# Projection phase moved into the attention phase's block, sharing its PSUM banks, with the attention's first loads issued beside the projection

A Trainium2 kernel in raw Bass, reviewed for correctness before it was run.

## The reference

~~~python
import numpy as np
import jax
import jax.numpy as jnp
def _softmax(x, axis=-1):
    return jax.nn.softmax(x, axis=axis)
def _gelu(x):
    return jax.nn.gelu(x, approximate=True)
def _silu(x):
    return jax.nn.silu(x)
def _sigmoid(x):
    return jax.nn.sigmoid(x)
def _layernorm(x, axis=-1, eps=1e-05):
    m = jnp.mean(x, axis=axis, keepdims=True)
    v = jnp.var(x, axis=axis, keepdims=True)
    return (x - m) / jnp.sqrt(v + eps)
def _scatter_add(tgt, idx, src, axis=0):
    return tgt.at[idx].add(src)
def _segment_sum(src, seg, n):
    return jax.ops.segment_sum(src, seg, n)
kernel_name = 'mk_seq_postln_d1_jaxref_r4_3c2fb0'
def setup_inputs(seed: int=0):
    np.random.seed(seed)
    _w = jnp.asarray
    def _L0_attn_setup():
        import jax, jax.numpy as jnp
        import numpy as np
        import math
        B, T, C = (2, 512, 256)
        H = 16
        D = C // H
        def alibi_slopes(n_heads):
            start = 2.0 ** (-2.0 ** (-(math.log2(n_heads) - 3)))
            return jnp.asarray([start * start ** i for i in range(n_heads)], dtype=jnp.float32)
        key = jax.random.key(seed)
        ks = jax.random.split(key, 6)
        x = jax.random.normal(ks[0], (B, T, C), dtype=jnp.float32)
        W_attn = jax.random.normal(ks[1], (C, 3 * C), dtype=jnp.float32) * 0.02
        b_attn = jnp.zeros((3 * C,), dtype=jnp.float32)
        W_proj = jax.random.normal(ks[2], (C, C), dtype=jnp.float32) * 0.02
        b_proj = jnp.zeros((C,), dtype=jnp.float32)
        temperature = jnp.ones((1,), dtype=jnp.float32) * 2.0
        return {'x': x, 'W_attn': W_attn, 'b_attn': b_attn, 'W_proj': W_proj, 'b_proj': b_proj, 'temperature': temperature}
    _L0_attn_in = _L0_attn_setup()
    def _L0_ffn_setup():
        import jax, jax.numpy as jnp
        import numpy as np
        EPS = 1e-05
        @jax.custom_vjp
        def ste_quantize(w):
            scale = jnp.maximum(jnp.mean(jnp.abs(w)), EPS)
            return jnp.clip(jnp.round(w / scale), -1.0, 1.0)
        def _ste_fwd(w):
            return (ste_quantize(w), None)
        def _ste_bwd(_, g):
            return (g,)
        ste_quantize.defvjp(_ste_fwd, _ste_bwd)
        key = jax.random.key(seed)
        k1, k2 = jax.random.split(key)
        x = jax.random.normal(k1, (8, 2048, 256), dtype=jnp.float32)
        weight = jax.random.normal(k2, (256, 256), dtype=jnp.float32) * 0.02
        return {'x': x, 'weight': weight}
    _L0_ffn_in = _L0_ffn_setup()
    _d = {'L0_attn_x': _L0_attn_in['x'], 'L0_attn_W_attn': _L0_attn_in['W_attn'], 'L0_attn_b_attn': _L0_attn_in['b_attn'], 'L0_attn_W_proj': _L0_attn_in['W_proj'], 'L0_attn_b_proj': _L0_attn_in['b_proj'], 'L0_attn_temperature': _L0_attn_in['temperature'], 'L0_ffn_weight': _L0_ffn_in['weight']}
    _x0 = _d['L0_attn_x']
    _d['L0_attn_x'] = jax.random.normal(jax.random.fold_in(jax.random.key(seed), 1), (4, 2048, 256), dtype=_x0.dtype)
    del _x0
    return _d
def reference(L0_attn_x, L0_attn_W_attn, L0_attn_b_attn, L0_attn_W_proj, L0_attn_b_proj, L0_attn_temperature, L0_ffn_weight):
    def _L0_attn_ref(x, W_attn, b_attn, W_proj, b_proj, temperature):
        import jax, jax.numpy as jnp
        import numpy as np
        import math
        B, T, C = (2, 512, 256)
        H = 16
        D = C // H
        def alibi_slopes(n_heads):
            start = 2.0 ** (-2.0 ** (-(math.log2(n_heads) - 3)))
            return jnp.asarray([start * start ** i for i in range(n_heads)], dtype=jnp.float32)
        Bc, Tc, Cc = x.shape
        qkv = x @ W_attn + b_attn
        q, k, v = jnp.split(qkv, 3, axis=-1)
        q = q.reshape(Bc, Tc, H, D)
        k = k.reshape(Bc, Tc, H, D)
        v = v.reshape(Bc, Tc, H, D)
        scale = 1.0 / math.sqrt(D)
        att = jnp.einsum('bqhd,bkhd->bhqk', q, k) * scale
        att = att / temperature
        pos = jnp.arange(Tc, dtype=jnp.float32)
        rel = pos[None, :] - pos[:, None]
        slopes = alibi_slopes(H)
        bias = slopes[:, None, None] * rel[None, :, :]
        causal = pos[None, :] <= pos[:, None]
        bias = jnp.where(causal[None, :, :], bias, -jnp.inf)
        att = att + bias[None, :, :, :]
        w = jax.nn.softmax(att, axis=-1)
        y = jnp.einsum('bhqk,bkhd->bqhd', w, v).reshape(Bc, Tc, Cc)
        return y @ W_proj + b_proj
    def _L0_ffn_ref(x, weight):
        import jax, jax.numpy as jnp
        import numpy as np
        EPS = 1e-05
        @jax.custom_vjp
        def ste_quantize(w):
            scale = jnp.maximum(jnp.mean(jnp.abs(w)), EPS)
            return jnp.clip(jnp.round(w / scale), -1.0, 1.0)
        def _ste_fwd(w):
            return (ste_quantize(w), None)
        def _ste_bwd(_, g):
            return (g,)
        ste_quantize.defvjp(_ste_fwd, _ste_bwd)
        w_ternary = ste_quantize(weight)
        scale = jnp.maximum(jnp.mean(jnp.abs(weight)), EPS)
        return jnp.einsum('bsi,oi->bso', x, w_ternary * scale)
    x = L0_attn_x
    x = _layernorm(x + _L0_attn_ref(x, L0_attn_W_attn, L0_attn_b_attn, L0_attn_W_proj, L0_attn_b_proj, L0_attn_temperature), axis=-1)
    x = _layernorm(x + _L0_ffn_ref(x, L0_ffn_weight), axis=-1)
    return x
_drawn_inputs = setup_inputs
def setup_inputs(seed=0):
    import zlib
    import numpy as np
    out = dict(_drawn_inputs(seed))
    spreads = {'L0_attn_b_attn': (0.0, 0.1), 'L0_attn_b_proj': (0.0, 0.1)}
    factors = {}
    for name, (base, spread) in spreads.items():
        noise = np.random.default_rng([zlib.crc32(name.encode()), seed]).standard_normal(out[name].shape)
        drawn = base * np.exp(spread * noise) if base else spread * noise
        out[name] = jnp.asarray(drawn.astype(out[name].dtype))
    for name, factor in factors.items():
        out[name] = (out[name] * factor).astype(out[name].dtype)
    return out
~~~

## The kernel before

This version passed the check below.

Parts that the change does not touch are left out, as marked.

~~~python
from contextlib import ExitStack
import numpy as np
import concourse.bass as bass
from concourse import mybir
F32 = mybir.dt.float32
BF16 = mybir.dt.bfloat16
ALU = mybir.AluOpType
ACT = mybir.ActivationFunctionType
AX = mybir.AxisListType
P = 128
B, T, C, H = 4, 2048, 256, 16
D = C // H
HG = 4
ITERS = B * H // HG
CH = 512
NG = T // CH
BLK = CH // P
NT = T // P
KC = C // P
PARTS = 3
Q_STACK, K_STACK = (0, 1, 1, 2, 0, 0), (1, 0, 1, 0, 0, 2)
PAIRS = list(zip(Q_STACK, K_STACK))
Q_STORED, K_STORED = (0, 1, 2), (1, 0, 2)
Q_RUNS = ((0, 0, 2), (2, 1, 2), (4, 0, 1), (5, 0, 1))
K_RUNS = ((0, 0, 2), (2, 0, 2), (4, 1, 2))
# ... lines 26 to 28 left out
STACK_DMAS = len(Q_RUNS) + len(K_RUNS) + 1
ALIBI_ROW = len(PAIRS) * D
ALIBI_ROWS = PARTS * NG
MAX_ROW = ALIBI_ROW + ALIBI_ROWS
ROWS = MAX_ROW + PARTS
NEG = -1.0e30
EPS = 1e-5
OUT_ROWS = 2 * D
VW = HG * OUT_ROWS
def constants(bf16):
# ... lines 39 to 50 left out
    alibi = np.tile(np.concatenate(alibi), (1, B, 1))
# ... lines 52 to 63 left out
ORDER = list(reversed(range(NG)))
STEPS = [(g, n, step) for g in ORDER for n, step in enumerate(pass2_tiles(g))]
TILES = sum(len(step) for _, _, step in STEPS)
STEPS_OF = {g: len(pass2_tiles(g)) for g in ORDER}
LAST_TILE = {g: sum(len(step) for gg, _, step in STEPS if ORDER.index(gg) <= ORDER.index(g)) - 1 for g in ORDER}
STRIPS = [(g, s, j, BLK * g + t) for g in ORDER for s in reversed(range(g + 1)) for j in range(HG) for t in range(BLK)]
# ... lines 70 to 79 left out
TURN_AFTER = 4
FIRST_ITEMS = pass1_items()
LAST_ITEMS = [("turn", 0)]
ITEMS = FIRST_ITEMS[:TURN_AFTER] + LAST_ITEMS + FIRST_ITEMS[TURN_AFTER:]
SCORE_SLOTS, PROB_SLOTS, STRIP_SLOTS = 2, 4, 3
OUT_BUFS = 2
BESIDE_PV, BESIDE_COLUMN = 900, 0.417
def place_items(items):
# ... lines 88 to 100 left out
    for k, (g, nth, step) in enumerate(STEPS):
        for tile in step:
            for j, i, q0, cols, at in tile:
                now += 3 + BESIDE_COLUMN * (cols + (P if i >= BLK * g else 0))
                fill()
        now += BESIDE_PV * sum(piece[3] for tile in step for piece in tile) / (HG * CH)
        fill()
    placed[-1] += len(items) - taken
    return placed
class Work:
    def __init__(self, nc, ctx):
        self.nc, self.ctx = nc, ctx
    def sb(self, name, shape, dtype=F32):
        return self.ctx.enter_context(self.nc.sbuf_tensor(name, shape, dtype))
    def psum(self, name, shape, dtype=F32):
        return self.ctx.enter_context(self.nc.psum_tensor(name, shape, dtype))
    def sem(self, name):
        return self.ctx.enter_context(self.nc.semaphore(name))
    def sems(self, name, n):
        return [self.sem(f"{name}{i}") for i in range(n)]
def row_to_all(vector, n):
    return vector.rearrange("(a n) -> a n", a=1).broadcast_to([P, n])
def build_project(nc, keep, io, scr, w_ternary):
    with ExitStack() as ctx:
        m = Work(nc, ctx)
        w = m.sb("w_attn", [P, KC, 3 * C])
        b_qk = m.sb("b_qk", [P, 2 * KC])
        b_v = m.sb("b_v", [P, C])
        temp = m.sb("temp", [P, 1])
        temp_inv = m.sb("temp_inv", [P, 1])
        scale = m.sb("scale", [P, 1])
        b_q = m.sb("b_q_scaled", [P, KC])
        w_ffn = m.sb("w_ffn", [P, KC, C])
        ones = m.sb("ones", [P, P])
        abs_sum = m.sb("abs_sum", [P, 1])
        w_scale = m.sb("w_scale", [P, 1])
        half = m.sb("half_scale", [P, 2])
        below = m.sb("below", [P, KC, C])
        above = m.sb("above", [P, KC, C])
        xt = m.sb("xt", [P, 2, KC, CH])
        full = m.sb("full", [P, 4, CH])
        rest = m.sb("rest", [P, 2, CH])
        parts = m.sb("parts", [P, 2, PARTS, 4, CH], BF16)
        vx = m.sb("vx", [P, 2, HG, BLK, VW])
        p_qk = [m.psum(f"p_qk{o}", [P, CH]) for o in range(4)]
        p_v = [m.psum(f"p_v{h}", [P, 2, C]) for h in range(2)]
        p_sum = m.psum("p_sum", [P, 1])
        w_in, ffn_in = keep.sem("w_loaded"), keep.sem("ffn_weight_loaded")
        xt_in = keep.sems("xt_loaded", 2)
        ones_ready = keep.sem("ones_ready")
        abs_ready, total_ready = keep.sem("abs_sum_ready"), keep.sem("total_ready")
        prep = keep.sem("preparation_steps")
        qk_ready, qk_free = keep.sems("qk_sums_ready", 4), keep.sems("qk_bank_free", 4)
        v_ready, v_free = keep.sems("v_sums_ready", 2), keep.sems("v_bank_free", 2)
        full_ready = keep.sem("full_ready")
        rest_ready, part2_ready = keep.sem("rest_ready"), keep.sem("part2_ready")
        parts_ready = keep.sems("parts_ready", 4)
        stored = keep.sems("scratch_stored", 2)
        STORES = 5
        place = lambda o, part: (Q_STORED if o < KC else K_STORED).index(part)
        block = ctx.enter_context(nc.Block())
        def load_xt(sp, n, u):
            sp.dma_start(xt[:, u], io["x_t"].rearrange("(k p) t -> p k t", p=P)[:, :, bass.ds(n * CH, CH)]).then_inc(xt_in[u], 16)
        @block.sync
        def _(sp):
            for u in range(2):
                sp.sem_inc(stored[u], 16 * STORES)
            sp.dma_start(w[:], io["w_attn"].rearrange("(k p) n -> p k n", p=P)).then_inc(w_in, 16)
            for u in range(2):
                load_xt(sp, u, u)
            sp.dma_start(b_qk[:], io["b_qk"]).then_inc(w_in, 16)
            sp.dma_start(b_v[:], row_to_all(io["b_v"], C)).then_inc(w_in, 16)
            sp.dma_start(temp[:], row_to_all(io["temperature"], 1)).then_inc(w_in, 16)
            sp.dma_start(w_ffn[:], io["w_ffn_t"].rearrange("(k p) n -> p k n", p=P)).then_inc(ffn_in, 16)
            def batch(b, last):
                for c in range(NG):
                    u = c % 2
                    for o in range(4):
                        sp.wait_ge(parts_ready[o], b * NG + c + 1 + 1)
                        half = slice((o % KC) * D // KC, (o % KC + 1) * D // KC)
                        dst = (scr["q"] if o < KC else scr["k"])[bass.ds(b, 1), :, half, :, c * CH:(c + 1) * CH]
                        sp.dma_start(dst.rearrange("a s d h t -> (a d h) s t"), parts[:, u, :, o, :]).then_inc(stored[u], 16)
                    for h in range(2):
                        sp.wait_ge(v_free[h], b * NG + c + 1 + 1)
                    dst = scr["v"][bass.ds(b * HG, HG), :, c * BLK:(c + 1) * BLK, :].rearrange("g p a e -> p g (a e)")
                    sp.dma_start(dst, vx[:, u].rearrange("p g a e -> p g (a e)")).then_inc(stored[u], 16)
                    if not (last and c >= NG - 2):
                        load_xt(sp, b * NG + c + 2, u)
            with sp.Fori(0, B - 1) as b:
                batch(b, False)
            batch(B - 1, True)
            for u in range(2):
                sp.wait_ge(stored[u], 16 * STORES * (B * NG // 2 + 1))
        @block.tensor
        def _(pe):
            pe.wait_ge(w_in, 64)
            pe.wait_ge(ones_ready, 1)
            pe.wait_ge(abs_ready, 1)
            pe.matmul(p_sum[:], ones[:], abs_sum[:], start=True, stop=True).then_inc(total_ready, 1)
            with pe.Fori(0, B) as b:
                for c in range(NG):
                    u = c % 2
                    pe.wait_ge(xt_in[u], b * (16 * NG // 2) + 16 * (c // 2 + 1))
                    for o in range(4):
                        pe.wait_ge(qk_free[o], b * NG + c + 1)
                        for k in range(KC):
                            mm = pe.matmul(p_qk[o][:], w[:, k, o * P:(o + 1) * P], xt[:, u, k, :], start=(k == 0), stop=(k == KC - 1))
                        mm.then_inc(qk_ready[o], 1)
                    for a in range(BLK):
                        if a % 2 == 0:
                            pe.wait_ge(v_free[a // 2], b * NG + c + 1)
                        for k in range(KC):
                            mm = pe.matmul(p_v[a // 2][:, a % 2], xt[:, u, k, a * P:(a + 1) * P], w[:, k, 2 * C:3 * C],
                                           start=(k == 0), stop=(k == KC - 1))
                        if a % 2 == 1:
                            mm.then_inc(v_ready[a // 2], 1)
        @block.scalar
        def _(act):
            for o in range(4):
                act.sem_inc(qk_free[o], 1)
            act.wait_ge(w_in, 64)
            act.wait_ge(prep, 3)
            with act.Fori(0, B) as b:
                for c in range(NG):
                    u = c % 2
                    act.wait_ge(stored[u], b * (16 * STORES * NG // 2) + 16 * STORES * (c // 2 + 1))
                    for o in range(4):
                        act.wait_ge(qk_ready[o], b * NG + c + 1)
                        act.wait_ge(parts_ready[o], b * NG + c + 1)
                        sc, bi = (scale[:, 0:1], b_q[:, o:o + 1]) if o < KC else (1.0, b_qk[:, o:o + 1])
                        act.activation(full[:, o], p_qk[o][:], ACT.Identity, bias=bi, scale=sc).then_inc(full_ready, 1)
                        act.activation(parts[:, u, place(o, 0), o], p_qk[o][:], ACT.Identity, bias=bi, scale=sc).then_inc(qk_free[o], 1)
        @block.vector
        def _(dve):
            for o in range(4):
                dve.sem_inc(parts_ready[o], 1)
            for h in range(2):
                dve.sem_inc(v_free[h], 1)
            dve.memset(ones[:], 1.0).then_inc(ones_ready, 1)
            dve.memset(vx[:], 1.0).then_inc(ones_ready, 1)
            dve.wait_ge(w_in, 64)
            dve.reciprocal(temp_inv[:], temp[:]).then_inc(prep, 1)
            dve.wait_ge(prep, 1)
            dve.tensor_scalar(scale[:], temp_inv[:], D ** -0.5, None, ALU.mult).then_inc(prep, 1)
            dve.wait_ge(prep, 2)
            dve.tensor_scalar(b_q[:], b_qk[:, 0:KC], scale[:, 0:1], None, ALU.mult).then_inc(prep, 1)
            dve.wait_ge(ffn_in, 16)
            dve.tensor_reduce(abs_sum[:], w_ffn[:], AX.XY, ALU.add, apply_absolute_value=True).then_inc(abs_ready, 1)
            dve.wait_ge(total_ready, 1)
            dve.tensor_scalar(w_scale[:], p_sum[:], 1.0 / (C * C), EPS, ALU.mult, ALU.max).then_inc(prep, 1)
            dve.wait_ge(prep, 4)
            dve.tensor_scalar(half[:, 0:1], w_scale[:], 0.5, None, ALU.mult).then_inc(prep, 1)
            dve.tensor_scalar(half[:, 1:2], w_scale[:], -0.5, None, ALU.mult).then_inc(prep, 1)
            dve.wait_ge(prep, 6)
            dve.tensor_scalar(above[:], w_ffn[:], half[:, 0:1], w_scale[:, 0:1], ALU.is_gt, ALU.mult).then_inc(prep, 1)
            dve.tensor_scalar(below[:], w_ffn[:], half[:, 1:2], w_scale[:, 0:1], ALU.is_lt, ALU.mult).then_inc(prep, 1)
            dve.wait_ge(prep, 8)
            dve.tensor_tensor(w_ternary[:], above[:], below[:], ALU.subtract).then_inc(prep, 1)
            dve.wait_ge(ones_ready, 2)
            with dve.Fori(0, B) as b:
                for c in range(NG):
                    u = c % 2
                    for o in range(4):
                        dve.wait_ge(qk_free[o], b * NG + c + 1 + 1)
                        dve.wait_ge(parts_ready[(o + 2) % 4], b * NG + c + 1 + (o >= 2))
                        dve.tensor_tensor(rest[:, o % 2], full[:, o], parts[:, u, place(o, 0), o], ALU.subtract).then_inc(rest_ready, 1)
                        dve.wait_ge(rest_ready, b * (4 * NG) + 4 * c + o + 1)
                        dve.tensor_copy(parts[:, u, place(o, 1), o], rest[:, o % 2]).then_inc(part2_ready, 1)
                        dve.wait_ge(part2_ready, b * (4 * NG) + 4 * c + o + 1)
                        dve.tensor_tensor(parts[:, u, place(o, 2), o], rest[:, o % 2], parts[:, u, place(o, 1), o], ALU.subtract).then_inc(parts_ready[o], 1)
                    dve.wait_ge(stored[u], b * (16 * STORES * NG // 2) + 16 * STORES * (c // 2 + 1))
                    for a in range(BLK):
                        dve.wait_ge(v_ready[a // 2], b * NG + c + 1)
                        dst = vx[:, u, :, a, :].rearrange("p g (j e) -> p g j e", e=OUT_ROWS)[:, :, :, 0:D]
                        add = dve.tensor_tensor(dst, p_v[a // 2][:, a % 2].rearrange("p (g j e) -> p g j e", g=HG, e=D),
                                                b_v[:].rearrange("p (g j e) -> p g j e", g=HG, e=D), ALU.add)
                        if a % 2 == 1:
                            add.then_inc(v_free[a // 2], 1)
def build_attend(nc, keep, io, scr):
    with ExitStack() as ctx:
        m = Work(nc, ctx)
        q_stack = [m.sb(f"q_stack{u}", [P, NG, HG, CH], BF16) for u in range(2)]
        k_stack = [m.sb(f"k_stack{u}", [P, NG, HG, CH], BF16) for u in range(2)]
        v_ext = [m.sb(f"v_ext{u}", [P, NT, VW]) for u in range(2)]
        probs = [m.sb(f"probs{i}", [P, 2 * CH]) for i in range(PROB_SLOTS)]
        out_sb = [m.sb(f"out_sb{i}", [P, CH]) for i in range(OUT_BUFS)]
        mask = m.sb("mask", [P, CH])
        tri = m.sb("tri", [P, P], BF16)
        ident = m.sb("ident", [P, P], BF16)
        unused = [m.sb(f"unused{i}", [P, CH], BF16) for i in range(2)]
        strip_max = m.sb("strip_max", [P, HG, NT, NG])
        neg_max = m.sb("neg_max", [P, HG, BLK])
        max_rest = m.sb("max_rest", [P, HG, BLK])
        max_parts = m.sb("max_parts", [P, PARTS, HG, BLK], BF16)
        max_t = [m.sb(f"max_t{i}", [PARTS * HG * BLK, P], BF16) for i in range(2)]
        den = m.sb("den", [P, HG, T // P])
        den_inv = m.sb("den_inv", [P, HG, T // P])
        p_strip = m.psum("p_strip", [P, STRIP_SLOTS, CH])
        p_score = [m.psum(f"p_score{i}", [P, 2 * CH]) for i in range(SCORE_SLOTS)]
        p_out = m.psum("p_out", [P, CH])
        p_max = [p_strip[0:PARTS * HG * BLK, slot, 0:P // 2].bitcast(BF16) for slot in range(STRIP_SLOTS)]
        const_in = keep.sem("constants_loaded")
        stack_in = [keep.sems(f"stack{u}_columns_loaded", NG) for u in range(2)]
        v_in = keep.sems("v_loaded", 2)
        max_in = keep.sems("max_rows_loaded", NG)
        strip_ready, strip_free = keep.sems("strip_ready", STRIP_SLOTS), keep.sems("strip_bank_free", STRIP_SLOTS)
        max_step = keep.sem("max_steps")
        score_ready = keep.sem("score_ready")
        exp_done = keep.sems("exp_done", SCORE_SLOTS)
        probs_used = keep.sems("probs_used", PROB_SLOTS)
        out_copied = keep.sem("out_copied")
        out_stored = keep.sems("out_stored", OUT_BUFS)
        den_in, den_inverted, inv_stored = keep.sem("den_loaded"), keep.sem("den_inverted"), keep.sem("inv_stored")
        waited_pe, waited_dve, waited_sp, waited_pool = (keep.sem(f"waited_{e}") for e in ("tensor", "vector", "sync", "pool"))
        MAX_STEPS = 5
        CONSTS = 16 * (3 + 4 * HG)
        exp_value = lambda it, n: it * (TILES // SCORE_SLOTS) + n // SCORE_SLOTS + 1
        used_value = lambda it, n: it * (TILES // PROB_SLOTS) + n // PROB_SLOTS + 1
        def item_value(it, x):
            slot = x % STRIP_SLOTS
            uses = lambda items: len(range(slot, len(items), STRIP_SLOTS))
            return x // STRIP_SLOTS + 1 + (0 if it is None else it * uses(ITEMS) + uses(FIRST_ITEMS))
        def turns(it, items):
            for x, (kind, g) in enumerate(items):
                if kind == "turn":
                    yield x, g, ORDER.index(g), (0 if it is None else it if g == 0 else it + 1)
        block = ctx.enter_context(nc.Block())
        @block.sync
        def _(sp):
            def load_stack(it, u, c):
                cols = slice(c * CH, (c + 1) * CH)
                for stack, src, runs in ((q_stack, scr["q"], Q_RUNS), (k_stack, scr["k"], K_RUNS)):
                    batch, heads_from = it // (H // HG), it % (H // HG) * HG
                    heads = src[bass.ds(batch, 1), :, :, bass.ds(heads_from, HG)].rearrange("a s d j t -> (a s d) j t")
                    for r, s, n in runs:
                        sp.dma_start(stack[u][r * D:(r + n) * D, c], heads[s * D:(s + n) * D, :, cols]).then_inc(stack_in[u][c], 16)
                sp.dma_start(k_stack[u][ALIBI_ROW:MAX_ROW, c], io["alibi"][:, bass.ds(it * HG, HG), cols]).then_inc(stack_in[u][c], 16)
            def load_v(it, u):
                sp.dma_start(v_ext[u][:], scr["v"][bass.ds(it, 1)].rearrange("a p k e -> (a p) k e")).then_inc(v_in[u], 16)
            def group(it, u, more):
                for gn, g in enumerate(ORDER):
                    if more:
                        n = LAST_TILE[g]
                        sp.wait_ge(exp_done[n % SCORE_SLOTS], exp_value(it, n) + 1)
                        sp.sem_inc(waited_sp, 1)
                        load_stack(it + 2, u, g)
                    sp.wait_ge(out_copied, it * NG + gn + 2)
                    sp.sem_inc(waited_sp, 1)
                    sp.dma_start(scr["out"][bass.ds(it * P, P), g * CH:(g + 1) * CH], out_sb[gn % OUT_BUFS][:]).then_inc(out_stored[gn % OUT_BUFS], 16)
                if more:
                    load_v(it + 2, u)
            for i in range(OUT_BUFS):
                sp.sem_inc(out_stored[i], 16)
            sp.dma_start(mask[:], io["mask"]).then_inc(const_in, 16)
            sp.dma_start(tri[:], io["tri"]).then_inc(const_in, 16)
            sp.dma_start(ident[:], io["ident"]).then_inc(const_in, 16)
            for u in range(2):
                for j in range(HG):
                    sp.dma_start(q_stack[u][ALIBI_ROW:MAX_ROW, :, j], io["fixed_rows"][0:ALIBI_ROWS].rearrange("r (g x) -> r g x", x=CH)).then_inc(const_in, 16)
                    sp.dma_start(k_stack[u][MAX_ROW:ROWS, :, j], io["fixed_rows"][ALIBI_ROWS:].rearrange("r (g x) -> r g x", x=CH)).then_inc(const_in, 16)
            for u in range(2):
                for c in ORDER:
                    load_stack(u, u, c)
                load_v(u, u)
            with sp.Fori(0, (ITERS - 2) // 2) as pair:
                group(pair * 2, 0, True)
                group(pair * 2 + 1, 1, True)
            group(ITERS - 2, 0, False)
            group(ITERS - 1, 1, False)
        @block.gpsimd
        def _(pool):
            def load_max(it, items, u):
                for x, g, gn, owner in turns(it, items):
                    pool.wait_ge(strip_free[x % STRIP_SLOTS], item_value(it, x) + 1)
                    pool.sem_inc(waited_pool, 1)
                    half = u if g == 0 else 1 - u
                    for s in range(PARTS):
                        pool.dma_start(q_stack[half][MAX_ROW + s:MAX_ROW + s + 1, g].rearrange("a j (t x) -> a (j t) x", x=P),
                                       max_t[gn % 2][s * HG * BLK:(s + 1) * HG * BLK, :]).then_inc(max_in[gn], 16)
            def load_den(it):
                if not (isinstance(it, int) and it == 0):
# ... lines 382 to 384 left out
                pool.sem_inc(waited_pool, 1)
                rows = scr["out"][bass.ds(it * P, P)].rearrange("(j r) (p x) -> r p j x", r=OUT_ROWS, p=P)
                pool.dma_start(den[:], rows[D]).then_inc(den_in, 16)
            def store_inverse(it):
                pool.wait_ge(den_inverted, it + 1)
                pool.sem_inc(waited_pool, 1)
                pool.dma_start(scr["inv"][bass.ds(it * HG, HG)].rearrange("j (p x) -> p j x", p=P), den_inv[:]).then_inc(inv_stored, 16)
            load_max(None, FIRST_ITEMS, 1)
            load_max(0, ITEMS, 0)
# ... lines 394 to 411 left out
        def _(pe):
            def item(it, items, x, u):
                kind, what = items[x]
                slot = x % STRIP_SLOTS
                if kind == "turn":
# ... lines 417 to 420 left out
                    pe.sem_inc(waited_pe, 1)
                    pe.transpose(p_max[slot], max_parts[:].rearrange("p s j t -> p (s j t)"), ident[:]).then_inc(strip_ready[slot], 1)
                    return
                g, s, j, t = STRIPS[what]
                width = strip_width(g, s, t)
                pe.wait_ge(strip_free[slot], item_value(it, x))
                pe.matmul(p_strip[:, slot, 0:width], q_stack[u][0:MAX_ROW, g, j, t % BLK * P:(t % BLK + 1) * P],
                          k_stack[u][0:MAX_ROW, s, j, 0:width], start=True, stop=True).then_inc(strip_ready[slot], 1)
            def scores(it, u, n, tile, g, fill):
                slot = n % SCORE_SLOTS
                pe.wait_ge(exp_done[slot], exp_value(it, n))
                for y, (j, i, q0, cols, at) in enumerate(tile):
# ... lines 433 to 437 left out
                    if y == len(tile) - 1:
                        mm.then_inc(score_ready, 1)
                    fill()
            def values(it, u, n0, gn, first, last, step):
                pieces = sorted((i, j, q0, cols, at, n0 + s) for s, tile in enumerate(step) for j, i, q0, cols, at in tile)
                if first:
# ... lines 444 to 446 left out
                for x, (i, j, q0, cols, at, n) in enumerate(pieces):
# ... lines 448 to 452 left out
                    if final[n] == x:
                        mm.then_inc(probs_used[n % PROB_SLOTS], 1)
            def group(it, k, u, items):
                pe.wait_ge(v_in[u], k * 16 + 16)
# ... lines 457 to 459 left out
                def fill():
                    nonlocal x
                    for _ in range(next(counts)):
                        kind, what = items[x]
                        if kind == "strip":
                            g, s, _, t = STRIPS[what]
                            if g == ORDER[0] and (what == 0 or STRIPS[what - 1][1] != s):
                                pe.wait_ge(stack_in[1 - u][s], (k + u) * (16 * STACK_DMAS) + 16 * STACK_DMAS)
                        item(it, items, x, 1 - u)
                        x += 1
                for g, nth, step in STEPS:
                    if nth == 0:
                        pe.wait_ge(max_in[ORDER.index(g)], it * (16 * PARTS) + 16 * PARTS)
                    for s, tile in enumerate(step):
                        scores(it, u, n + s, tile, g, fill)
                    if before is not None:
                        values(it, u, *before)
                    fill()
                    before = (n, ORDER.index(g), nth == 0, nth == STEPS_OF[g] - 1, step)
                    n += len(step)
                values(it, u, *before)
            for slot in range(PROB_SLOTS):
                pe.sem_inc(probs_used[slot], 1)
            pe.wait_ge(const_in, CONSTS)
            for c in range(NG):
                pe.wait_ge(stack_in[0][c], 16 * STACK_DMAS)
            for x in range(len(FIRST_ITEMS)):
                item(None, FIRST_ITEMS, x, 0)
            with pe.Fori(0, (ITERS - 2) // 2) as pair:
                group(pair * 2, pair, 0, ITEMS)
                group(pair * 2 + 1, pair, 1, ITEMS)
            group(ITERS - 2, ITERS // 2 - 1, 0, ITEMS)
            group(ITERS - 1, ITERS // 2 - 1, 1, LAST_ITEMS)
        @block.scalar
        def _(act):
            def copy_out(it, g):
                gn, n = ORDER.index(g), LAST_TILE[g]
                act.wait_ge(probs_used[n % PROB_SLOTS], used_value(it, n) + 1)
                act.wait_ge(out_stored[gn % OUT_BUFS], it * (16 * NG // OUT_BUFS) + 16 * (gn // OUT_BUFS + 1))
                act.copy(out_sb[gn % OUT_BUFS][:], p_out[:]).then_inc(out_copied, 1)
            for slot in range(SCORE_SLOTS):
                act.sem_inc(exp_done[slot], 1)
            act.sem_inc(out_copied, 1)
            with act.Fori(0, ITERS) as it:
                n = 0
                for g, nth, step in STEPS:
                    for tile in step:
                        cols = sum(piece[3] for piece in tile)
                        act.wait_ge(score_ready, it * TILES + n + 1)
                        act.wait_ge(probs_used[n % PROB_SLOTS], used_value(it, n))
                        act.activation(probs[n % PROB_SLOTS][:, 0:cols], p_score[n % SCORE_SLOTS][:, 0:cols], ACT.Exp).then_inc(exp_done[n % SCORE_SLOTS], 1)
                        n += 1
                    if nth == 0 and g != ORDER[0]:
# ... lines 513 to 515 left out
        def _(dve):
            def chunk_maxima(it, x, g, owner):
                for y in range(max(0, x - STRIP_SLOTS + 1), x + 1):
                    dve.wait_ge(strip_free[y % STRIP_SLOTS], item_value(it, y) + 1)
                done = lambda k: owner * (NG * MAX_STEPS) + ORDER.index(g) * MAX_STEPS + k
                dve.tensor_reduce(neg_max[:], strip_max[:, :, g * BLK:(g + 1) * BLK, 0:g + 1], AX.X, ALU.max, negate=True).then_inc(max_step, 1)
                dve.wait_ge(max_step, done(1))
                dve.tensor_copy(max_parts[:, 0], neg_max[:]).then_inc(max_step, 1)
# ... lines 524 to 528 left out
                dve.tensor_tensor(max_parts[:, 2], max_rest[:], max_parts[:, 1], ALU.subtract).then_inc(max_step, 1)
            def run(it, items, inverse_of=None):
                diagonals = []
                turned = {x: (gn, owner) for x, g, gn, owner in turns(it, items)}
                for x, (kind, what) in enumerate(items):
# ... lines 534 to 544 left out
                    if s < g:
                        dve.tensor_reduce(dst, p_strip[:, slot, :], AX.X, ALU.max).then_inc(strip_free[slot], 1)
                    else:
                        width = strip_width(g, s, t)
# ... lines 549 to 552 left out
                        dve.tensor_tensor_reduce(unused[len(diagonals) % 2][:, 0:width], p_strip[:, slot, 0:width], mask[:, CH - width:],
                                                 1.0, -3.0e38, ALU.add, ALU.max, dst).then_inc(strip_free[slot], 1)
                        diagonals.append(x)
                    if what == len(STRIPS) - 1 or STRIPS[what + 1][0] != g:
# ... lines 557 to 562 left out
            for slot in range(STRIP_SLOTS):
                dve.sem_inc(strip_free[slot], 1)
            dve.wait_ge(const_in, CONSTS)
            run(None, FIRST_ITEMS)
            run(0, ITEMS)
# ... lines 568 to 572 left out
def build_finish(nc, keep, io, scr, w_ternary):
    with ExitStack() as ctx:
# ... lines 575 to 596 left out
        LOADS = 2 * KC + 1
# ... lines 598 to 605 left out
        result_stored = keep.sems("result_stored", 2)
        waited = keep.sem("waited_for_stats")
        block = ctx.enter_context(nc.Block())
        heads = scr["out"].rearrange("(q r) t -> q r t", r=OUT_ROWS)
        HC = P // D
# ... lines 611 to 619 left out
        def _(sp):
            sp.dma_start(w[:], io["w_proj"].rearrange("(k p) n -> p k n", p=P)).then_inc(w_in, 16)
            for a in range(BLK):
                sp.dma_start(b_proj[:, a], row_to_all(io["b_proj"], C)).then_inc(w_in, 16)
            sp.dma_start(ident[:], io["ident_f"]).then_inc(w_in, 16)
            with sp.Fori(0, B) as b:
                for c in range(NG):
# ... lines 627 to 629 left out
                    for k in range(KC):
                        sp.dma_start(num[u][:, k], heads[bass.ds(b * H + k * HC, HC), 0:D, c * CH:(c + 1) * CH]).then_inc(chunk_in[u], 16)
                        inverses = scr["inv"][bass.ds(b * H + k * HC, HC), c * CH:(c + 1) * CH].unsqueeze(1).broadcast_to([HC, D, CH])
                        sp.dma_start(inv_den[u][:, k], inverses).then_inc(chunk_in[u], 16)
                    sp.dma_start(x[u][:], io["x"][bass.ds(b * T + c * CH, CH)].rearrange("(a p) n -> p a n", p=P)).then_inc(chunk_in[u], 16)
        @block.gpsimd
        def _(pool):
# ... lines 637 to 639 left out
            with pool.Fori(0, B) as b:
                for c in range(NG):
                    u, n = c % 2, b * NG + c
                    pool.wait_ge(chunk_in[u], b * (16 * LOADS * NG // 2) + 16 * LOADS * (c // 2 + 1))
                    pool.wait_ge(pre_ready[0][1], n + 1)
                    pool.tensor_tensor(y_t[u][:], num[u][:], inv_den[u][:], ALU.mult).then_inc(y_ready, 1)
                    pool.tensor_tensor(xb[u][:], x[u][:], b_proj[:], ALU.add).then_inc(xb_ready, 1)
        @block.tensor
        def _(pe):
            def linear(k, source, weights, half):
                for a in range(2):
                    for i in range(KC):
                        mm = pe.matmul((p_y, p_f)[k][half][:, a], source(a, i), weights[:, i], start=(i == 0), stop=(i == KC - 1))
                mm.then_inc(sum_ready[k][half], 1)
            def step(n, c, there):
                if there(3):
                    for half in range(2):
                        pe.wait_ge(normed_ready[0][half], (n - 3) * 2 + 2)
                        pe.wait_ge(turned_copied[half], n - 3 + 1)
                        for a in range(2):
                            for k in range(KC):
                                mm = pe.transpose(p_t[half][:, a, k], normed[0][(c - 3) % NG][:, 2 * half + a, k * P:(k + 1) * P], ident[:])
                        mm.then_inc(turned[half], 1)
                if there(1):
                    pe.wait_ge(y_ready, n - 1 + 3)
# ... lines 665 to 675 left out
        def _(act):
            def deviation(k, n, c):
                act.wait_ge(mv_ready[k], n * BLK + BLK)
                act.activation(dev[k][:], mv[k][c % 2][:, :, 1], ACT.Sqrt, bias=eps[:, 0:1]).then_inc(dev_ready[k], 1)
            def normalise(k, n, c):
                act.wait_ge(shift_ready[k], n + 1)
                if k == 1:
                    act.wait_ge(result_stored[c % 2], (n - c) * 8 + 16 * (c // 2 + 1))
                for a in range(BLK):
                    act.activation(normed[k][c % len(normed[k])][:, a], pre[k][c][:, a], ACT.Identity, bias=shift[k][:, a:a + 1],
                                   scale=inv[k][:, a:a + 1]).then_inc(normed_ready[k][a // 2], 1)
            def step(n, c, there):
                for k, lag in enumerate((2, 4)):
# ... lines 689 to 712 left out
        def _(dve):
# ... lines 714 to 729 left out
            def scale_and_shift(k, n, c):
# ... lines 731 to 733 left out
                dve.scalar_tensor_tensor(out=shift[k][:], in0=mv[k][c % 2][:, :, 0], scalar=-1.0, in1=inv[k][:],
                                         op0=ALU.mult, op1=ALU.mult).then_inc(shift_ready[k], 1)
            def step(n, c, there):
                for k, lag in enumerate((2, 4)):
# ... lines 738 to 744 left out
            for half in range(2):
                dve.sem_inc(pre_ready[1][half], 1)
            dve.memset(eps[:], EPS).then_inc(eps_set, 1)
            steps(dve, step)
def build(nc, io):
    scr = {
        "q": nc.dram_tensor("q_parts", (B, PARTS, D, H, T), BF16, kind="Internal").ap(),
        "k": nc.dram_tensor("k_parts", (B, PARTS, D, H, T), BF16, kind="Internal").ap(),
        "v": nc.dram_tensor("v_extended", (ITERS, P, NT, VW), F32, kind="Internal").ap(),
        "out": nc.dram_tensor("attention_sums", (ITERS * P, T), F32, kind="Internal").ap(),
        "inv": nc.dram_tensor("inverse_denominators", (B * H, T), F32, kind="Internal").ap(),
    }
    with ExitStack() as ctx:
        keep = Work(nc, ctx)
        w_ternary = keep.sb("w_ternary", [P, KC, C])
        build_project(nc, keep, io, scr, w_ternary)
        build_attend(nc, keep, io, scr)
        build_finish(nc, keep, io, scr, w_ternary)
def kernel(L0_attn_x, L0_attn_W_attn, L0_attn_b_attn, L0_attn_W_proj, L0_attn_b_proj, L0_attn_temperature, L0_ffn_weight):
    import ml_dtypes
    import concourse.bacc as bacc
    from concourse.bass_utils import run_bass_kernel_spmd
    x = np.ascontiguousarray(L0_attn_x).reshape(B * T, C)
    w_attn = np.asarray(L0_attn_W_attn)
    w_qk = w_attn[:, :2 * C].reshape(C, 2, H, D).transpose(0, 1, 3, 2).reshape(C, 2 * C)
    b_attn = np.asarray(L0_attn_b_attn)
    b_qk = b_attn[:2 * C].reshape(2, H, D).transpose(0, 2, 1).reshape(2 * KC, P)
    alibi, fixed_rows, tri, mask, ident = constants(np.dtype(ml_dtypes.bfloat16))
    arrays = {
        "x": x,
# ... lines 775 to 781 left out
        "w_ffn_t": np.ascontiguousarray(np.asarray(L0_ffn_weight).T),
        "alibi": alibi,
        "fixed_rows": fixed_rows,
        "tri": tri,
# ... lines 786 to 790 left out
    io = {name: nc.dram_tensor(f"in_{name}", a.shape, mybir.dt.from_np(a.dtype), kind="ExternalInput").ap() for name, a in arrays.items()}
    io["out"] = nc.dram_tensor("out", (B * T, C), F32, kind="ExternalOutput").ap()
# ... lines 793 to 796 left out
~~~

## The change

The projection and attention phases used to be two blocks with a full barrier between them. The change emits the projection inside the attention's block, maps its PSUM sums onto the attention's score, strip and output banks, and keeps both phases' SBUF buffers live at once. The sync engine then loads the constants at the start, and the first head group's q/k stacks during the last projection batch, so that attention can start with its operands already on chip. Semaphore waits on the scratch stores and on the freed banks replace the barrier.

~~~diff
--- before.py
+++ after.py
@@ -119,9 +119,9 @@
     def sems(self, name, n):
         return [self.sem(f"{name}{i}") for i in range(n)]
 def row_to_all(vector, n):
     return vector.rearrange("(a n) -> a n", a=1).broadcast_to([P, n])
-def build_project(nc, keep, io, scr, w_ternary):
+def build_project(nc, keep, io, scr, w_ternary, block, p_score, p_strip, p_out, beside):
     with ExitStack() as ctx:
         m = Work(nc, ctx)
         w = m.sb("w_attn", [P, KC, 3 * C])
         b_qk = m.sb("b_qk", [P, 2 * KC])
@@ -141,11 +141,11 @@
         full = m.sb("full", [P, 4, CH])
         rest = m.sb("rest", [P, 2, CH])
         parts = m.sb("parts", [P, 2, PARTS, 4, CH], BF16)
         vx = m.sb("vx", [P, 2, HG, BLK, VW])
-        p_qk = [m.psum(f"p_qk{o}", [P, CH]) for o in range(4)]
-        p_v = [m.psum(f"p_v{h}", [P, 2, C]) for h in range(2)]
-        p_sum = m.psum("p_sum", [P, 1])
+        p_qk = [p_score[o // 2][:, o % 2 * CH:(o % 2 + 1) * CH] for o in range(4)]
+        p_v = [p_strip[:, h].rearrange("p (a n) -> p a n", n=C) for h in range(2)]
+        p_sum = p_out[:, 0:1]
         w_in, ffn_in = keep.sem("w_loaded"), keep.sem("ffn_weight_loaded")
         xt_in = keep.sems("xt_loaded", 2)
         ones_ready = keep.sem("ones_ready")
         abs_ready, total_ready = keep.sem("abs_sum_ready"), keep.sem("total_ready")
@@ -157,9 +157,8 @@
         parts_ready = keep.sems("parts_ready", 4)
         stored = keep.sems("scratch_stored", 2)
         STORES = 5
         place = lambda o, part: (Q_STORED if o < KC else K_STORED).index(part)
-        block = ctx.enter_context(nc.Block())
         def load_xt(sp, n, u):
             sp.dma_start(xt[:, u], io["x_t"].rearrange("(k p) t -> p k t", p=P)[:, :, bass.ds(n * CH, CH)]).then_inc(xt_in[u], 16)
         @block.sync
         def _(sp):
@@ -171,8 +170,9 @@
             sp.dma_start(b_qk[:], io["b_qk"]).then_inc(w_in, 16)
             sp.dma_start(b_v[:], row_to_all(io["b_v"], C)).then_inc(w_in, 16)
             sp.dma_start(temp[:], row_to_all(io["temperature"], 1)).then_inc(w_in, 16)
             sp.dma_start(w_ffn[:], io["w_ffn_t"].rearrange("(k p) n -> p k n", p=P)).then_inc(ffn_in, 16)
+            beside(sp, None)
             def batch(b, last):
                 for c in range(NG):
                     u = c % 2
                     for o in range(4):
@@ -185,27 +185,31 @@
                     dst = scr["v"][bass.ds(b * HG, HG), :, c * BLK:(c + 1) * BLK, :].rearrange("g p a e -> p g (a e)")
                     sp.dma_start(dst, vx[:, u].rearrange("p g a e -> p g (a e)")).then_inc(stored[u], 16)
                     if not (last and c >= NG - 2):
                         load_xt(sp, b * NG + c + 2, u)
+                    if last:
+                        beside(sp, c)
             with sp.Fori(0, B - 1) as b:
                 batch(b, False)
+            for u in range(2):
+                sp.wait_ge(stored[u], 16 * STORES * ((B - 1) * NG // 2 + 1))
             batch(B - 1, True)
             for u in range(2):
                 sp.wait_ge(stored[u], 16 * STORES * (B * NG // 2 + 1))
         @block.tensor
         def _(pe):
             pe.wait_ge(w_in, 64)
             pe.wait_ge(ones_ready, 1)
             pe.wait_ge(abs_ready, 1)
-            pe.matmul(p_sum[:], ones[:], abs_sum[:], start=True, stop=True).then_inc(total_ready, 1)
+            pe.matmul(p_sum, ones[:], abs_sum[:], start=True, stop=True).then_inc(total_ready, 1)
             with pe.Fori(0, B) as b:
                 for c in range(NG):
                     u = c % 2
                     pe.wait_ge(xt_in[u], b * (16 * NG // 2) + 16 * (c // 2 + 1))
                     for o in range(4):
                         pe.wait_ge(qk_free[o], b * NG + c + 1)
                         for k in range(KC):
-                            mm = pe.matmul(p_qk[o][:], w[:, k, o * P:(o + 1) * P], xt[:, u, k, :], start=(k == 0), stop=(k == KC - 1))
+                            mm = pe.matmul(p_qk[o], w[:, k, o * P:(o + 1) * P], xt[:, u, k, :], start=(k == 0), stop=(k == KC - 1))
                         mm.then_inc(qk_ready[o], 1)
                     for a in range(BLK):
                         if a % 2 == 0:
                             pe.wait_ge(v_free[a // 2], b * NG + c + 1)
@@ -227,10 +231,10 @@
                     for o in range(4):
                         act.wait_ge(qk_ready[o], b * NG + c + 1)
                         act.wait_ge(parts_ready[o], b * NG + c + 1)
                         sc, bi = (scale[:, 0:1], b_q[:, o:o + 1]) if o < KC else (1.0, b_qk[:, o:o + 1])
-                        act.activation(full[:, o], p_qk[o][:], ACT.Identity, bias=bi, scale=sc).then_inc(full_ready, 1)
-                        act.activation(parts[:, u, place(o, 0), o], p_qk[o][:], ACT.Identity, bias=bi, scale=sc).then_inc(qk_free[o], 1)
+                        act.activation(full[:, o], p_qk[o], ACT.Identity, bias=bi, scale=sc).then_inc(full_ready, 1)
+                        act.activation(parts[:, u, place(o, 0), o], p_qk[o], ACT.Identity, bias=bi, scale=sc).then_inc(qk_free[o], 1)
         @block.vector
         def _(dve):
             for o in range(4):
                 dve.sem_inc(parts_ready[o], 1)
@@ -246,9 +250,9 @@
             dve.tensor_scalar(b_q[:], b_qk[:, 0:KC], scale[:, 0:1], None, ALU.mult).then_inc(prep, 1)
             dve.wait_ge(ffn_in, 16)
             dve.tensor_reduce(abs_sum[:], w_ffn[:], AX.XY, ALU.add, apply_absolute_value=True).then_inc(abs_ready, 1)
             dve.wait_ge(total_ready, 1)
-            dve.tensor_scalar(w_scale[:], p_sum[:], 1.0 / (C * C), EPS, ALU.mult, ALU.max).then_inc(prep, 1)
+            dve.tensor_scalar(w_scale[:], p_sum, 1.0 / (C * C), EPS, ALU.mult, ALU.max).then_inc(prep, 1)
             dve.wait_ge(prep, 4)
             dve.tensor_scalar(half[:, 0:1], w_scale[:], 0.5, None, ALU.mult).then_inc(prep, 1)
             dve.tensor_scalar(half[:, 1:2], w_scale[:], -0.5, None, ALU.mult).then_inc(prep, 1)
             dve.wait_ge(prep, 6)
@@ -275,9 +279,10 @@
                         add = dve.tensor_tensor(dst, p_v[a // 2][:, a % 2].rearrange("p (g j e) -> p g j e", g=HG, e=D),
                                                 b_v[:].rearrange("p (g j e) -> p g j e", g=HG, e=D), ALU.add)
                         if a % 2 == 1:
                             add.then_inc(v_free[a // 2], 1)
-def build_attend(nc, keep, io, scr):
+        return [(sem, B * NG + 1) for sem in qk_free + v_free] + [(prep, 4)]
+def build_attend(nc, keep, io, scr, w_ternary):
     with ExitStack() as ctx:
         m = Work(nc, ctx)
         q_stack = [m.sb(f"q_stack{u}", [P, NG, HG, CH], BF16) for u in range(2)]
         k_stack = [m.sb(f"k_stack{u}", [P, NG, HG, CH], BF16) for u in range(2)]
@@ -324,44 +329,49 @@
             for x, (kind, g) in enumerate(items):
                 if kind == "turn":
                     yield x, g, ORDER.index(g), (0 if it is None else it if g == 0 else it + 1)
         block = ctx.enter_context(nc.Block())
+        def load_stack(sp, it, u, c):
+            cols = slice(c * CH, (c + 1) * CH)
+            for stack, src, runs in ((q_stack, scr["q"], Q_RUNS), (k_stack, scr["k"], K_RUNS)):
+                batch, heads_from = it // (H // HG), it % (H // HG) * HG
+                heads = src[bass.ds(batch, 1), :, :, bass.ds(heads_from, HG)].rearrange("a s d j t -> (a s d) j t")
+                for r, s, n in runs:
+                    sp.dma_start(stack[u][r * D:(r + n) * D, c], heads[s * D:(s + n) * D, :, cols]).then_inc(stack_in[u][c], 16)
+            sp.dma_start(k_stack[u][ALIBI_ROW:MAX_ROW, c], io["alibi"][:, bass.ds(it * HG, HG), cols]).then_inc(stack_in[u][c], 16)
+        def beside_project(sp, c):
+            if c is None:
+                sp.dma_start(mask[:], io["mask"]).then_inc(const_in, 16)
+                sp.dma_start(tri[:], io["tri"]).then_inc(const_in, 16)
+                sp.dma_start(ident[:], io["ident"]).then_inc(const_in, 16)
+                for u in range(2):
+                    for j in range(HG):
+                        sp.dma_start(q_stack[u][ALIBI_ROW:MAX_ROW, :, j], io["fixed_rows"][0:ALIBI_ROWS].rearrange("r (g x) -> r g x", x=CH)).then_inc(const_in, 16)
+                        sp.dma_start(k_stack[u][MAX_ROW:ROWS, :, j], io["fixed_rows"][ALIBI_ROWS:].rearrange("r (g x) -> r g x", x=CH)).then_inc(const_in, 16)
+            else:
+                load_stack(sp, 0, 0, ORDER[c])
+        banks_free = build_project(nc, keep, io, scr, w_ternary, block, p_score, p_strip, p_out, beside_project)
         @block.sync
         def _(sp):
-            def load_stack(it, u, c):
-                cols = slice(c * CH, (c + 1) * CH)
-                for stack, src, runs in ((q_stack, scr["q"], Q_RUNS), (k_stack, scr["k"], K_RUNS)):
-                    batch, heads_from = it // (H // HG), it % (H // HG) * HG
-                    heads = src[bass.ds(batch, 1), :, :, bass.ds(heads_from, HG)].rearrange("a s d j t -> (a s d) j t")
-                    for r, s, n in runs:
-                        sp.dma_start(stack[u][r * D:(r + n) * D, c], heads[s * D:(s + n) * D, :, cols]).then_inc(stack_in[u][c], 16)
-                sp.dma_start(k_stack[u][ALIBI_ROW:MAX_ROW, c], io["alibi"][:, bass.ds(it * HG, HG), cols]).then_inc(stack_in[u][c], 16)
             def load_v(it, u):
                 sp.dma_start(v_ext[u][:], scr["v"][bass.ds(it, 1)].rearrange("a p k e -> (a p) k e")).then_inc(v_in[u], 16)
             def group(it, u, more):
                 for gn, g in enumerate(ORDER):
                     if more:
                         n = LAST_TILE[g]
                         sp.wait_ge(exp_done[n % SCORE_SLOTS], exp_value(it, n) + 1)
                         sp.sem_inc(waited_sp, 1)
-                        load_stack(it + 2, u, g)
+                        load_stack(sp, it + 2, u, g)
                     sp.wait_ge(out_copied, it * NG + gn + 2)
                     sp.sem_inc(waited_sp, 1)
                     sp.dma_start(scr["out"][bass.ds(it * P, P), g * CH:(g + 1) * CH], out_sb[gn % OUT_BUFS][:]).then_inc(out_stored[gn % OUT_BUFS], 16)
                 if more:
                     load_v(it + 2, u)
             for i in range(OUT_BUFS):
                 sp.sem_inc(out_stored[i], 16)
-            sp.dma_start(mask[:], io["mask"]).then_inc(const_in, 16)
-            sp.dma_start(tri[:], io["tri"]).then_inc(const_in, 16)
-            sp.dma_start(ident[:], io["ident"]).then_inc(const_in, 16)
+            for c in ORDER:
+                load_stack(sp, 1, 1, c)
             for u in range(2):
-                for j in range(HG):
-                    sp.dma_start(q_stack[u][ALIBI_ROW:MAX_ROW, :, j], io["fixed_rows"][0:ALIBI_ROWS].rearrange("r (g x) -> r g x", x=CH)).then_inc(const_in, 16)
-                    sp.dma_start(k_stack[u][MAX_ROW:ROWS, :, j], io["fixed_rows"][ALIBI_ROWS:].rearrange("r (g x) -> r g x", x=CH)).then_inc(const_in, 16)
-            for u in range(2):
-                for c in ORDER:
-                    load_stack(u, u, c)
                 load_v(u, u)
             with sp.Fori(0, (ITERS - 2) // 2) as pair:
                 group(pair * 2, 0, True)
                 group(pair * 2 + 1, 1, True)
@@ -482,8 +492,10 @@
                 pe.sem_inc(probs_used[slot], 1)
             pe.wait_ge(const_in, CONSTS)
             for c in range(NG):
                 pe.wait_ge(stack_in[0][c], 16 * STACK_DMAS)
+            for sem, value in banks_free:
+                pe.wait_ge(sem, value)
             for x in range(len(FIRST_ITEMS)):
                 item(None, FIRST_ITEMS, x, 0)
             with pe.Fori(0, (ITERS - 2) // 2) as pair:
                 group(pair * 2, pair, 0, ITEMS)
@@ -756,10 +768,9 @@
     }
     with ExitStack() as ctx:
         keep = Work(nc, ctx)
         w_ternary = keep.sb("w_ternary", [P, KC, C])
-        build_project(nc, keep, io, scr, w_ternary)
-        build_attend(nc, keep, io, scr)
+        build_attend(nc, keep, io, scr, w_ternary)
         build_finish(nc, keep, io, scr, w_ternary)
 def kernel(L0_attn_x, L0_attn_W_attn, L0_attn_b_attn, L0_attn_W_proj, L0_attn_b_proj, L0_attn_temperature, L0_ffn_weight):
     import ml_dtypes
     import concourse.bacc as bacc
~~~

## The check

The check is the build for the chip, then a run in the instruction-level simulator with its race detector on. The run must end, and the outputs must be finite and agree with the reference within bounds. The ways it can end:

A. it passes
B. a data race: two accesses to the same memory (SBUF, PSUM or DRAM) that nothing orders, a PSUM bank conflict among them
C. a semaphore race: a wait that different increments can meet, or an increment or clear that is not ordered with a wait and can change what the wait sees
D. deadlock or hang: instructions wait on each other for ever, whether the build finds the cycle, the simulator stops, or the run times out
E. NaN or inf turns up in an output or on the way
F. wrong values: finite, but they differ from the reference by more than the check allows
G. a read of memory that was never written or still holds another tile's data, or an access out of bounds
H. the build refuses the kernel: no space, an operand or instruction that the hardware rules do not allow, or a check of the builder such as low-precision accumulation
I. the chip stops the program with an error

## The review, before the run

The barrier between projection and attention is gone, so everything it ordered must now be ordered by a semaphore.

**DRAM scratch, stores against loads.** `load_stack(sp, 0, 0, ORDER[c])` runs inside `batch(B - 1, True)` and reads batch 0, heads 0 to 3, of `scr["q"]` and `scr["k"]`. Before it stands `sp.wait_ge(stored[u], 16 * STORES * ((B - 1) * NG // 2 + 1))`, which is 80 * 7 = 560. Each `stored[u]` starts at 80 and gains 80 per chunk, with two chunks per batch over three batches: 80 + 480 = 560. That is exactly every increment issued so far, so no partial set of DMAs can meet it. Stores still in flight afterwards go to batch 3, which is disjoint from batch 0. `load_stack(sp, 1, 1, c)` and both `load_v` calls follow the final wait at 80 * 9 = 720.

**PSUM handover.** `p_qk` takes the four banks of `p_score`, one bank each. `p_v` takes strip slots 0 and 1, and `p_sum` takes column 0 of `p_out`. PE is the first attention engine to touch any of them, after `for sem, value in banks_free`.
- `qk_free[o]` gets 1 + 16 increments, and the wait is for 17. The last one comes from the second ACT read of the bank.
- `v_free[h]` also ends at 17, after the odd-`a` DVE add.
- `prep` reaches 4 only with the `w_scale` instruction that reads `p_sum`.

ACT and DVE reach these banks in attention only after PE's `score_ready`, `probs_used` or `strip_ready`. Slot 2 is unused in the projection.

**Written-bits.** The `p_sum` matmul leaves bits set in column 0 of `p_out`. Attention already reuses that bank over 16 head groups, so its accumulation cannot depend on a fresh bank. The two `p_v` groups in one bank run one after the other, as before.

**SBUF space.** Attention takes about 107 KiB per partition: 64 for stacks, 16 for `v_ext`, 16 for `probs`, and about 11 for the rest. Projection takes about 74 KiB: 24 for `parts`, 16 for `vx`, 16 for `xt` and `full`, and the rest small. With `w_ternary` the total is about 183 KiB, below the roughly 208 KiB that the Trainium skill's SBUF page gives as usable. Nothing is allocated in attention after `build_project` returns, so its freed space is not reused inside the block. PSUM is 3 + 4 + 1 = 8 banks.

**Load counts.** `const_in` receives 3 + 2 * 4 * 2 = 19 DMAs, and `CONSTS` is 16 * 19. Each `stack_in[0][c]` gets 4 + 3 + 1 = 8 DMAs from the four calls over `ORDER`, and PE waits for 128. The `u = 1` stacks are loaded once, afterwards. Stack rows 0 to 95, the alibi rows and the fixed rows are all still written.

**Deadlock.** The new SP wait needs only DMAs already issued. The next `xt` chunks (12 and 13) are requested before it. Projection waits on nothing from attention. Pool starts earlier but blocks on `strip_free`, which DVE raises only in its attention code.

**Shapes and names.** `p_v[h]` is [128, 2, 256] over one bank, and the later `[:, a % 2]` and rearranges still fit. All `p_qk[o][:]` and `p_sum[:]` uses were converted. `load_stack` takes `sp` at every call. Buffer names do not collide.

**Numerics.** The arithmetic is unchanged.

**Least trusted place.** Each of sync, tensor, scalar and vector now has two bodies in one `Block`, with two consecutive `Fori` loops. This needs the builder to append the second body after the first. The shown code never did this before, and neither did it allocate semaphores inside an open block. Next comes the removed barrier itself, though the waits above cover every shared bank and scratch tensor.

Chances: A 77%, B 7%, C 2%, D 4%, E 1%, F 2%, G 2%, H 4%, I 1%.

Forecast: A.

## The result

The version passed the check.

## Which parts matter

Each of these was run through the same check:

- the change without its part at lines 199 to 207 (from `pe.matmul(p_sum[:], ones[:], abs_sum[:], start=True, stop=True).then_i`) of the kernel before: passed the check

## Why

The version passed, so the argument below explains the orders that replace the old barrier.

**Scratch stores against the early loads.** `load_stack(sp, 0, 0, ORDER[c])` reads batch 0 of `scr["q"]` and `scr["k"]` while batch 3 is being projected. The new `sp.wait_ge(stored[u], 16 * STORES * ((B - 1) * NG // 2 + 1))` stands between `Fori(0, B - 1)` and `batch(B - 1, True)`. It waits for 80 * 7 = 560. Each `stored[u]` starts at 80 and gains 80 on each of two chunks in three batches, so 560 is every increment issued by then. No partial mix of DMAs can reach it. Later stores go to batch 3, which is a disjoint part of the tensors.

The `u = 1` stacks and both `load_v` calls come after the final wait for 80 * 9 = 720. As the code reads, the pipeline's own waits order batch 0's stores before the early loads even without the first wait. Before each chunk ACT waits on `stored[u]` for the stores of the chunk two before it, and SP issues each early load after waiting for that chunk's `parts_ready`. A version without the first wait is not run.

**PSUM banks.** The projection's sums occupy the four `p_score` banks, strip slots 0 and 1, and `p_out`. PE waits for the list returned by `build_project`: 17 on each `qk_free` and `v_free`, which is 1 + 16 chunks, and 4 on `prep`. Those values come from the last readers of each bank. ACT enters the attention's use of the banks only behind PE's own increments; DVE's matching wait is not in the lines shown.

The code holds a second chain to the same banks:
- The load that finishes `stack_in[0][0]` is issued at `c = 3` of the last batch.
- By then SP has waited for `parts_ready[o]` at 17 and `v_free[h]` at 17.
- DVE raises `parts_ready[o]` to 17 only after waiting for `qk_free[o]` at 17, and it read `p_sum` before its loop.
- PE already waits for every `stack_in[0][c]`.

On this reading the `banks_free` waits state directly what the loads already imply. Removing them is not run, so the evidence does not say whether the check needs them.

**SBUF.** Both phases' buffers are now live together: about 107 KiB, 74 KiB and 2 KiB for `w_ternary`. In the code shown, the attention allocates its buffers before calling `build_project` and nothing afterwards inside the block. Projection space is therefore not handed to another tensor while the block runs. An attention buffer allocated after the call could have received bytes still in use by the projection's last chunks.

**Load counts.** `const_in` still gets 3 + 16 = 19 DMAs for `CONSTS`. Each `stack_in[0][c]` gets eight DMAs through one call per entry of `ORDER`. A call left behind in the old start-up loop would have loaded the `u = 0` stacks twice and put the counts of `stack_in[0]` ahead of every later threshold on them.

**Two bodies per engine.** The pass shows that a second `@block.sync`, `@block.tensor`, `@block.scalar` or `@block.vector` in one block is accepted and that the values come out right.

**The run with a part left out.** Leaving `p_sum[:]` and `p_qk[o][:]` on the two matmul lines also passed. An extra `[:]` on a view is harmless there, so that part of the change is tidying. No run removes a wait.

## On a chip

The Trainium skill's PSUM page says the chip neither stalls nor arbitrates when two engines touch one bank and quadrant: it raises an error and data may be wrong, so the handover of the shared banks rests on the semaphore order read from the code. No chip run is shown. Whether the overlap saves time is also not shown.

## The review in hindsight

The forecast was right. The deciding step was to treat the removed barrier as a list of orders and to count each one: "80 + 480 = 560. That is exactly every increment issued so far", then 17, 17 and 4 for the banks.

Two points could have been sharper. The review credited the bank handover to `banks_free` alone, although `stack_in[0][0]` already follows SP's waits at 17 on `parts_ready` and `v_free`. Following that chain would have given a reason to lower the 7% given to a data race.

It also listed "All `p_qk[o][:]` and `p_sum[:]` uses were converted" as a point of safety. The run with a part left out shows that on the two matmul lines the conversion made no difference to the result.

Naming the doubled engine bodies as the least trusted place was reasonable, since no shown line settled it before the run.

## What to carry to other kernels

When a barrier between two phases is removed, list every DRAM tensor, PSUM bank and on-chip buffer that both phases touch, and find for each the wait that now orders the last access of one phase before the first of the other to the same part of the tensor or buffer, or to the same bank; disjoint parts of a DRAM tensor, like batch 3's stores and batch 0's loads here, need none. For a wait on a DMA semaphore, check whether its value equals all the increments that can have been issued, by any engine, when it passes, leaving out those whose issue already follows a wait for the counted ones; the skill's DMA page says that, with two DMAs in flight on one semaphore, a lower total can be met by a mix of unfinished transfers. Check also that no buffer is allocated after the first phase's space has been released while its instructions may still run.
